# A change to a kernel

A Trainium2 kernel in raw Bass. Each change is traced through the code before it is run; then its result is given, and at the end why.

## The inputs

The reference program's inputs, by name, type and shape:

~~~text
x: float32 [4, 512, 512]
ctx_1024: float32 [4, 512, 256]
L0_xattn_Wq: float32 [128, 256]
L0_xattn_bq: float32 [128]
L0_xattn_Wk: float32 [128, 256]
L0_xattn_bk: float32 [128]
L0_ffn_gate_w: float32 [2048, 512]
L0_ffn_up_w: float32 [2048, 512]
L0_ffn_down_w: float32 [512, 2048]
~~~

## The kernel

This version passes the check below. Parts that the changes do not touch are left out, as marked.

~~~python
from contextlib import ExitStack, contextmanager
import concourse.bass as bass
from concourse import mybir
F32 = mybir.dt.float32
BF16 = mybir.dt.bfloat16
F16 = mybir.dt.float16
I32 = mybir.dt.int32
ALU = mybir.AluOpType
ACT = mybir.ActivationFunctionType
AX = mybir.AxisListType
P = 128
BLOCK = 32
FP8_MAX = 448.0
TINY = 1e-30
LN_EPS = 1e-5
MAGIC = float(2 ** 20)
MAGIC_FLOOR = 1.5 * 2 ** 14
EXPONENT_BITS = 0x7F800000
X_SCALE = float(2 ** 10)
ROOM = 64.0
TURN_STEPS = 20
SLOT_STEPS = 15
def xattn_ffn(nc, x, ctxT, wqT, bq, wkT, bk, gate_w, up_w, down_w, ident, out):
    B, L, H = x.shape
    C = ctxT.shape[1]
    I = gate_w.shape[0]
    LT = L // P
    HT = H // P
    CT = C // P
    IT = I // P
    CH = I // 512
    RT = B * LT
    UNIT = 2048
    GROUPS = UNIT // 512
    RING = LT
# ... lines 36 to 42 left out
    x1_dram = nc.dram_tensor("x1_dram", (RT, P, H), F32, kind="Internal").ap()
    with ExitStack() as stack:
        def sb(name, shape, dt):
            return stack.enter_context(nc.sbuf_tensor(name, shape, dt))
        def bank(name):
            return stack.enter_context(nc.psum_tensor(name, [P, 512], F32))
        def sem(name):
            return stack.enter_context(nc.semaphore(name))
        gu_hi = sb("gu_hi", [P, HT, 2, CH, 512], F16)
        gu_lo = sb("gu_lo", [P, HT, 2, CH, 512], F16)
        dn_hi = sb("dn_hi", [P, IT, H], F16)
        dn_lo = sb("dn_lo", [P, IT, H], F16)
        X = sb("X", [P, LT, H], F32)
        h = sb("h", [P, RING, UNIT], F32)
        W = [sb(f"W{k}", [P, UNIT], F32) for k in range(3)]
        absW = sb("absW", [P, UNIT], BF16)
        AT = sb("AT", [P, HT, 512], F32)
# ... lines 60 to 70 left out
        NB = UNIT // BLOCK
# ... lines 72 to 95 left out
        XB = H // BLOCK
# ... lines 97 to 104 left out
        XT = R1
# ... lines 106 to 109 left out
        hT = AT[:, :, :].bitcast(F16).rearrange("p g (a n) -> p g a n", a=2)
# ... lines 111 to 115 left out
        G = [bank(f"G{i}") for i in range(4)]
        TB = [bank(f"TB{i}") for i in range(2)]
        AB = [bank(f"AB{i}") for i in range(2)]
# ... lines 119 to 149 left out
        wd_ready = sem("wd_ready")
        turned = sem("turned")
        hi_ready = sem("hi_ready")
        rest_ready = sem("rest_ready")
        lo_ready = sem("lo_ready")
        xs_ready = sem("xs_ready")
        xr_ready = sem("xr_ready")
# ... lines 157 to 170 left out
        habs_ready = sem("habs_ready")
        hd_ready = sem("hd_ready")
        hhi_ready = sem("hhi_ready")
        hlo_ready = sem("hlo_ready")
        down_ready = sem("down_ready")
        down_taken = sem("down_taken")
        class Steps:
            def __init__(self, s):
                self.s, self.base, self.n, self.turn, self.each = s, 0, 0, 0, 0
            def done(self, instruction):
                instruction.then_inc(self.s, 1)
                self.n += 1
            @property
            def value(self):
                return self.turn * self.each + (self.base + self.n)
            def enter(self, turn, each):
                self.base, self.n, self.turn, self.each = self.base + self.n, 0, turn, each
            def leave(self, turns):
                assert self.n == self.each, (self.n, self.each)
                self.base, self.n, self.turn, self.each = self.base + turns * self.each, 0, 0, 0
        ROWS0 = 2
        def unit(b, k):
            return (0, 1, 3)[k] if isinstance(b, int) and b == 0 else 3 * b + (k + 1)
        UNITS = 3 * B + 1
        def rows0_half(half):
            return (rows0[:, half * UNIT // 2:(half + 1) * UNIT // 2], slice(half * NB // 2, (half + 1) * NB // 2))
        def group(u, g):
            return g % 2, 4 * u + g
        def unit_part(gu, dn, k, g, b):
            if k < 2:
                return gu[:, g, k, b, :]
            return dn[:, 4 * g:4 * g + 4, bass.ds(b * P, P)]
        FIRST, LAST = RING, RT - 1
        def run_slots(slot, fori):
            slot(FIRST, result=False)
            with fori(FIRST + 1, LAST) as r:
                slot(r)
            slot(LAST, last=True)
        TAIL = RT - RING
        def hidden_rows(j):
            return W[0 if isinstance(j, int) and j == TAIL else 1][:, :]
        def hidden_parts(j):
            which = 0 if isinstance(j, int) and j > TAIL and (j - TAIL) % 2 else 2
            return W[which][:, :].bitcast(F16).rearrange("p (a n) -> p a n", a=2)
        def down_bank(j):
            return AB[(j - TAIL + 1) % 2 if isinstance(j, int) and j >= TAIL else 0]
        def odown_of(j):
            return odown[:, j - TAIL + 1 if isinstance(j, int) and j >= TAIL else 0, :]
        block = stack.enter_context(nc.Block())
        @block.sync
        def _(sp):
            def load_unit(b, k):
                rows = (gate_rows, up_rows, down_rows)[k]
                dst = W[k][:, :] if k == 2 else W[k][:, :].rearrange("p (t n) -> p t n", n=H)
                sp.dma_start(dst, rows[b]).then_inc(w_in[k], 16)
            def store_rows(b):
                sp.wait_ge(xm_taken, LT * b + LT)
                sp.dma_start(x1_dram[bass.ds(b * LT, LT)].rearrange("t p h -> p t h"), X[:, :, :]).then_inc(x1_written, 16)
            def loads(b):
                sp.wait_ge(turned, group(unit(b - 1, 0), 4)[1])
                load_unit(b, 0)
                sp.wait_ge(xm_ready, LT * b)
                sp.dma_start(ctx_sb[:, :, :], ctx_cols[b]).then_inc(ctx_in, 16)
                store_rows(b - 1)
                sp.wait_ge(turned, group(unit(b - 1, 1), 4)[1])
                load_unit(b, 1)
                sp.wait_ge(x1_written, 16 * b)
                if isinstance(b, int):
                    sp.wait_ge(rows0_ready, LT)
                sp.dma_start(X[:, :, :], x_rows[b]).then_inc(x_in, 16)
                sp.wait_ge(turned, group(unit(b - 1, 2), 4)[1])
                load_unit(b, 2)
            sp.dma_start(ctx_sb[:, :, :], ctx_cols[0]).then_inc(ctx_in, 16)
            load_unit(0, 0)
            for dst, src in ((wq_sb[:, :, :], wqT.rearrange("(t p) d -> p t d", p=P)),
                             (wk_sb[:, :, :], wkT.rearrange("(t p) d -> p t d", p=P)),
                             (bq_sb[:, :], bq), (bk_sb[:, :], bk), (idf[:, :], ident)):
                sp.dma_start(dst, src).then_inc(consts_in, 16)
            sp.dma_start(X[:, :, :], x_rows[0]).then_inc(x_in, 16)
            load_unit(0, 1)
            load_unit(0, 2)
            loads(1)
            with sp.Fori(2, B) as b:
                loads(b)
            sp.wait_ge(turned, group(unit(B - 1, 0), 4)[1])
            sp.dma_start(row_in, x1_dram[FIRST]).then_inc(row_loaded, 16)
            store_rows(B - 1)
            sp.wait_ge(x1_written, 16 * B)
            def load_row(r):
                sp.dma_start(row_in, x1_dram[r]).then_inc(row_loaded, 16)
            def load_residual(j):
                sp.dma_start(row_out, x1_dram[j]).then_inc(residual_loaded, 16)
            def store_out(j):
                sp.wait_ge(down_taken, j + 1)
                sp.dma_start(out_rows[j], row_out).then_inc(out_written, 16)
                sp.wait_ge(out_written, 16 * (j + 1))
            load_residual(0)
            def next_row(r):
                sp.wait_ge(xnorm_ready, r - FIRST)
                load_row(r)
            next_row(FIRST + 1)
            with sp.Fori(FIRST + 2, RT) as r:
                next_row(r)
                store_out(r - (FIRST + 2))
                load_residual(r - (FIRST + 1))
            with sp.Fori(RT - FIRST - 2, RT - 1) as j:
                store_out(j)
                load_residual(j + 1)
            store_out(RT - 1)
        @block.gpsimd
        def _(pool):
            own = Steps(pool_step)
            def carry_wait(n):
                nc.gpsimd.tensor_tensor(pool_idle[:, n:n + 1], mhalf[:, 0:1], mhalf[:, 0:1], ALU.mult)
            def inverse_std(m, n, ready):
                own.done(nc.gpsimd.tensor_scalar(veps[:, 0:n], m[:, :, 1], LN_EPS, 1.0, ALU.add, ALU.mult))
                own.done(nc.gpsimd.tensor_scalar(nmean[:, 0:n], m[:, :, 0], -1.0, 0.0, ALU.mult, ALU.add))
                pool.wait_ge(pool_step, own.value)
                own.done(nc.gpsimd.tensor_tensor(rstd[:, 0:n], veps[:, 0:n], mhalf[:, 0:n], ALU.pow))
                pool.wait_ge(pool_step, own.value)
                nc.gpsimd.tensor_tensor(nmr[:, 0:n], nmean[:, 0:n], rstd[:, 0:n], ALU.mult).then_inc(ready, 1)
            def unit_max(b, k):
                pool.wait_ge(smax_ready, 3 * b + (k + 1))
                carry_wait(1 + k)
                nc.gpsimd.partition_all_reduce(umax[:, k:k + 1], smax[:, k:k + 1], P,
                                               bass.bass_isa.ReduceOp.max).then_inc(umax_ready, 1)
            own.done(nc.gpsimd.memset(mhalf[:, :], -0.5))
            pool.wait_ge(pool_step, own.value)
            unit_max(0, 0)
            pool.wait_ge(stats_ready, 1)
            inverse_std(mv, LT, rstd_ready)
            unit_max(0, 1)
            pool.wait_ge(stats_ready, 2)
            inverse_std(mv, LT, rstd_ready)
            unit_max(0, 2)
            with pool.Fori(1, B) as b:
                own.enter(b - 1, 3)
                unit_max(b, 0)
                pool.wait_ge(stats_ready, b + 2)
                carry_wait(0)
                inverse_std(mv, LT, rstd_ready)
                unit_max(b, 1)
                unit_max(b, 2)
                own.leave(B - 1)
            with pool.Fori(0, RT - FIRST) as n:
                own.enter(n, 3)
                pool.wait_ge(xs_ready, n + 1)
                carry_wait(0)
                inverse_std(xmv[:, :].unsqueeze(1), 1, xr_ready)
                own.leave(RT - FIRST)
        @block.tensor
        def _(pe):
            def turn4(dst, tiles):
                for j, t in enumerate(tiles):
                    last = pe.matmul(dst[:, j * P:(j + 1) * P], t, idf[:, :], is_transpose=True,
                                     start=(j == 0), stop=(j == 3))
                return last
            def turn_group(u, g, tiles):
                which, n = group(u, g)
                if not isinstance(n, int) or n >= 2:
                    pe.wait_ge(lo_ready, n - 1)
                turn4(TB[which], tiles).then_inc(turned, 1)
            def subtract_hi(u, g, hi):
                which, n = group(u, g)
                pe.wait_ge(hi_ready, n + 1)
                pe.matmul(TB[which][:, :], neg_id[:, :], hi, start=False, stop=True,
                          skip_group_check=True).then_inc(rest_ready, 1)
            def half_products(n, g, tile, chunk):
                dst = G[2 * n[0] + g]
                m = 0
                for j in range(HT):
                    for a, w in ((xT_hi, gu_hi), (xT_hi, gu_lo), (xT_lo, gu_hi)):
                        last = pe.matmul(dst[:, :], a[:, tile, j * P:(j + 1) * P], w[:, j, g, chunk, :],
                                         start=(m == 0), stop=(m == 3 * HT - 1))
                        m += 1
                last.then_inc((gate_ready, up_ready)[g], 1)
            def turn_unit(b, k):
                u = unit(b, k)
                pe.wait_ge(wd_ready, u + 1)
                for pair in range(GROUPS // 2):
                    for g in (2 * pair, 2 * pair + 1):
                        if k < 2:
                            tiles = [W[k][:, t * H + g * P:t * H + (g + 1) * P] for t in range(4)]
                        else:
                            tiles = [W[k][:, (4 * g + t) * P:(4 * g + t + 1) * P] for t in range(4)]
                        turn_group(u, g, tiles)
                    yield
                    for g in (2 * pair, 2 * pair + 1):
                        subtract_hi(u, g, unit_part(gu_hi, dn_hi, k, g, b))
                    yield
            def turn(b, attention=True, products=True):
                taken = 14 * b
                nothing = iter(())
                def half(r, g):
                    if products:
                        if r == 0 and g == 0:
                            pe.wait_ge(lo_ready, group(3 * b - 1, 4)[1])
                        if g == 0:
                            pe.wait_ge(h_ready, LT * b + (r - LT + 1))
                        half_products((r % 2,), g, r, b - 1)
                def attend(step, *args):
                    if attention:
                        step(*args)
                def project(i):
                    w = (wq_sb, wk_sb)[i]
                    pe.wait_ge(ctx_in, 16 * b + 16)
                    if not isinstance(b, int):
                        pe.wait_ge(xm_taken, LT * b + (i - 1))
                    for t in range(CT):
                        last = pe.matmul(AB[i][:, :], w[:, t, :], ctx_sb[:, t, :], start=(t == 0), stop=(t == CT - 1))
                    last.then_inc(att_ready, 1)
                def energies(nt):
                    pe.wait_ge(att_taken, taken + max(nt + 1, 2))
                    pe.matmul(AB[nt % 2][:, :], qT[:, nt * P:(nt + 1) * P], kT,
                              start=True, stop=True).then_inc(energy_ready, 1)
                def turn_probs(nt):
                    pe.wait_ge(att_taken, taken + (nt + 7))
                    pe.wait_ge(probs_ready, LT * b + (nt + 1))
                    turn4(AB[nt % 2], [probs[:, nt, j * P:(j + 1) * P] for j in range(HT)]).then_inc(att_ready, 1)
                def turn_rows(lt):
                    if lt < 2:
                        pe.wait_ge(att_taken, taken + (lt + 5))
                    else:
                        pe.wait_ge(xm_taken, LT * b + (lt - 1))
                    pe.wait_ge(xn_ready, LT * b + (lt + 1))
                    turn4(AB[lt % 2], [xn[:, lt % 2, j * P:(j + 1) * P] for j in range(HT)]).then_inc(att_ready, 1)
                def attend_rows(lt, tiles=range(HT)):
                    if tiles[0] == 0:
                        pe.wait_ge(att_taken, taken + max(lt + 11, 12))
                    for j in tiles:
                        last = pe.matmul(AB[lt % 2][:, :], XT[:, lt % 2, j * P:(j + 1) * P], AT[:, j, :],
                                         start=(j == 0), stop=(j == HT - 1))
                    if tiles[-1] == HT - 1:
                        last.then_inc(xm_ready, 1)
# ... lines 405 to 437 left out
                attend(turn_rows, 3)
                if not products:
                    next(gate)
                if not attention:
                    pe.wait_ge(xm_taken, RT)
                    turn_row(FIRST)
                half(3, 0)
                if products:
# ... lines 446 to 455 left out
                half(3, 1)
                for part in (gate, up):
                    for _ in part:
                        pass
            pe.wait_ge(consts_in, 80)
            pe.wait_ge(const_ready, 2)
            turn(0, products=False)
            for pair, (done, count) in enumerate(((rows0_d, 1), (wd_ready, ROWS0 + 1))):
                pe.wait_ge(done, count)
                for t in (2 * pair, 2 * pair + 1):
                    turn_group(ROWS0, t, [rows0[:, t * H + j * P:t * H + (j + 1) * P] for j in range(HT)])
                for t in (2 * pair, 2 * pair + 1):
                    subtract_hi(ROWS0, t, xT_hi[:, t, :])
            with pe.Fori(1, B) as b:
                turn(b)
            def turn_parts(bank, parts, tiles):
                for a in range(2):
                    for j, t in enumerate(tiles):
                        c = (4 * a + j) * P
                        last = pe.matmul(bank[:, :].bitcast(F16)[:, c:c + P], parts[:, a, t * P:(t + 1) * P], idh[:, :],
                                         is_transpose=True, start=(c == 0), stop=(c == 7 * P))
                return last
            def turn_row(r):
                pe.wait_ge(xlo_ready, r - (FIRST - 1))
                turn_parts(AB[1], x_parts, range(HT)).then_inc(x_turned, 1)
            turn(B, attention=False)
            def turn_hidden(j, g):
                which, n = group(j + UNITS, g)
                pe.wait_ge(lo_ready, n - 1)
                turn_parts(TB[which], hidden_parts(j), range(4 * g, 4 * g + 4)).then_inc(turned, 1)
            def down_group(j, g):
                pe.wait_ge(lo_ready, group(j + UNITS, g)[1] + 1)
                for k in range(4 * g, 4 * g + 4):
                    cols = slice((k - 4 * g) * P, (k - 4 * g + 1) * P)
                    for a, w in ((0, dn_hi), (0, dn_lo), (1, dn_hi)):
                        last = pe.matmul(down_bank(j)[:, :], hT[:, g, a, cols], w[:, k, :],
                                         start=(k == 0 and a == 0 and w is dn_hi), stop=(k == IT - 1 and a == 1))
                if g == 3:
                    last.then_inc(down_ready, 1)
            def slot(r, result=True, last=False):
                j = r - RING
                def products(c):
                    pe.wait_ge(h_ready, 4 * r + (c + 1))
                    half_products((c % 2,), 0, RING, c)
                    half_products((c % 2,), 1, RING, c)
                pe.wait_ge(xT_ready, r - (FIRST - 1))
                for c in range(3):
                    products(c)
                pe.wait_ge(hlo_ready, r - (RING - 1))
                turn_hidden(j, 0)
                turn_hidden(j, 1)
                products(3)
                if not last:
                    turn_row(r + 1)
                if result:
                    pe.wait_ge(down_taken, r - RING)
                down_group(j, 0)
                turn_hidden(j, 2)
                down_group(j, 1)
                turn_hidden(j, 3)
                down_group(j, 2)
                down_group(j, 3)
            run_slots(slot, pe.Fori)
            groups = [(j, g) for j in range(TAIL, RT) for g in range(GROUPS)]
            def turn_next(j, g):
                if g == 0:
                    pe.wait_ge(hlo_ready, j + 1)
                turn_hidden(j, g)
            turn_next(*groups[0])
            for n, (j, g) in enumerate(groups):
                if n + 1 < len(groups):
                    turn_next(*groups[n + 1])
                if g == 0 and j > TAIL:
                    pe.wait_ge(down_taken, j - 1)
                down_group(j, g)
        @block.scalar
        def _(act):
            def take(dst, src, ready, count, signal, func=ACT.Copy, **kw):
                act.wait_ge(ready, count)
                nc.scalar.activation(dst, src, func, **kw).then_inc(signal, 1)
            def split_unit(u, dst, as_tiles=False, at_once=2):
                for first in range(0, GROUPS, at_once):
                    for part, ready, signal in ((0, turned, hi_ready), (1, rest_ready, lo_ready)):
                        for g in range(first, first + at_once):
                            which, n = group(u, g)
                            src = TB[which][:, :]
                            if as_tiles:
                                src = src.rearrange("p (j n) -> p j n", n=P)
                            take(dst(part, g), src, ready, n + 1, signal)
                        yield
            def split_weight(b, k):
                return split_unit(unit(b, k), lambda part, g: unit_part(*((gu_hi, dn_hi), (gu_lo, dn_lo))[part], k, g, b),
                                  as_tiles=(k == 2))
            def unit_abs(u, v):
                if not isinstance(u, int) or u > 0:
                    act.wait_ge(wabs_used, u)
                act.wait_ge(wv_ready, u + 1)
                nc.scalar.activation(absW[:, :], v, ACT.Abs, scale=MAGIC).then_inc(wabs_ready, 1)
            def silu_of(n, pair, factor):
                act.wait_ge(gate_ready, n + 1)
                nc.scalar.activation(silu[:, pair, :], G[2 * pair][:, :], ACT.Silu,
                                     scale=factor).then_inc(silu_ready, 1)
            def turn(b, attention=True, products=True):
                nothing = iter(())
                def silu_tile(r):
                    if products:
                        if r == 0:
                            act.wait_ge(unscale_ready, b)
                        silu_of(LT * b + (r - LT), r % 2, now_unscale[:, 0:1])
                def attend(step, *args):
                    if attention:
                        step(*args)
                def take_projection(i):
                    take((qT, kT)[i], AB[i][:, :], att_ready, 10 * b + (i + 1), att_taken,
                         func=ACT.Identity, bias=(bq_sb, bk_sb)[i][:, 0:1])
                def exponentials(nt):
                    act.wait_ge(nmax_ready, LT * b + (nt + 1))
                    nc.scalar.activation(probs[:, nt, :], AB[nt % 2][:, :], ACT.Exp, bias=nmax[:, nt:nt + 1],
                                         accum_out=esum[:, nt:nt + 1]).then_inc(att_taken, 1)
                def take_probs(nt):
                    take(AT[:, :, nt * P:(nt + 1) * P], AB[nt % 2][:, :].rearrange("p (j n) -> p j n", n=P),
                         att_ready, 10 * b + (nt + 5), att_taken)
                def normalize(lt):
                    if lt == 0:
                        act.wait_ge(rstd_ready, b + 1 if isinstance(b, int) and b == 0 else b + 2)
                    nc.scalar.activation(xn[:, lt % 2, :], X[:, lt, :], ACT.Identity,
                                         scale=rstd[:, lt:lt + 1], bias=nmr[:, lt:lt + 1]).then_inc(xn_ready, 1)
                def take_rows(lt):
                    take(XT[:, lt % 2, :], AB[lt % 2][:, :], att_ready, 10 * b + (lt + (3 if lt < 2 else 7)), att_taken)
                down = split_weight(b - 1, 2) if products else nothing
                gate, up = (split_weight(b, 0), split_weight(b, 1)) if attention else (nothing, nothing)
                def abs_of(k):
                    if attention:
                        unit_abs(unit(b, k), W[k][:, :])
                if not attention:
                    silu_tile(0)
                    normalize_row(FIRST)
# ... lines 593 to 640 left out
                if products:
# ... lines 642 to 644 left out
                    next(up, None)
                else:
                    next(gate)
                    abs_of(1)
# ... lines 649 to 656 left out
            def normalize_rows0():
                act.wait_ge(rstd_ready, 2)
                for lt in range(LT):
                    nc.scalar.activation(rows0[:, lt * H:(lt + 1) * H], X[:, lt, :], ACT.Identity,
                                         scale=rstd[:, lt:lt + 1], bias=nmr[:, lt:lt + 1]).then_inc(rows0_ready, 1)
            def rows0_absolutes(half):
                ready, count, done = ((rows0_v, 1, rows0_abs), (wv_ready, ROWS0 + 1, wabs_ready))[half]
                act.wait_ge(wabs_used, ROWS0)
                act.wait_ge(ready, count)
                nc.scalar.activation(absW[:, half * UNIT // 2:(half + 1) * UNIT // 2], rows0_half(half)[0],
                                     ACT.Abs, scale=MAGIC).then_inc(done, 1)
            act.wait_ge(consts_in, 80)
            act.wait_ge(x_in, 16)
            turn(0, products=False)
            rows0_absolutes(1)
            for _ in split_unit(ROWS0, lambda part, t: (xT_hi, xT_lo)[part][:, t, :]):
                pass
            unit_abs(unit(0, 2), W[2][:, :])
            with act.Fori(1, B) as b:
                turn(b)
            def normalize_row(r):
                act.wait_ge(xr_ready, r - (FIRST - 1))
                nc.scalar.activation(xw, row_in, ACT.Identity,
                                     scale=rstd[:, 0:1], bias=nmr[:, 0:1]).then_inc(xnorm_ready, 1)
            def row_abs(r):
                act.wait_ge(xv_ready, r - (FIRST - 1))
                nc.scalar.activation(absX, xw, ACT.Abs, scale=MAGIC).then_inc(xabs_ready, 1)
            def row_hi(r):
                act.wait_ge(xd_ready, r - (FIRST - 1))
                nc.scalar.activation(x_parts[:, 0, :], xw, ACT.Copy).then_inc(xhi_ready, 1)
            def take_row(r):
                take(xT[:, :, RING, :], AB[1][:, :].bitcast(F16).rearrange("p (a n) -> p a n", a=2),
                     x_turned, r - (FIRST - 1), xT_ready)
            turn(B, attention=False)
            def hidden_abs(j):
                act.wait_ge(hv_ready, j + 1)
                nc.scalar.activation(absW[:, :], hidden_rows(j), ACT.Abs, scale=MAGIC).then_inc(habs_ready, 1)
            def hidden_hi(j, turned_before):
                act.wait_ge(hd_ready, j + 1)
                act.wait_ge(turned, 4 * turned_before + 4 * (UNITS + 1))
                nc.scalar.activation(hidden_parts(j)[:, 0, :], hidden_rows(j), ACT.Copy).then_inc(hhi_ready, 1)
            def take_hidden(j, g):
                which, n = group(j + UNITS, g)
                take(hT[:, g, :, :], TB[which][:, :].bitcast(F16).rearrange("p (a n) -> p a n", a=2),
                     turned, n + 1, lo_ready)
            def slot(r, result=True, last=False):
                j = r - RING
                hidden_abs(j)
                silu_of(4 * r, 0, unscale[:, 0, 0:1])
                hidden_hi(j, j - 1)
                silu_of(4 * r + 1, 1, unscale[:, 0, 1:2])
                if last:
                    hidden_abs(TAIL)
                else:
                    normalize_row(r + 1)
                silu_of(4 * r + 2, 0, unscale[:, 0, 2:3])
                take_hidden(j, 0)
                take_hidden(j, 1)
                if not last:
                    row_abs(r + 1)
                    row_hi(r + 1)
                silu_of(4 * r + 3, 1, unscale[:, 0, 3:4])
                if not last:
                    take_row(r + 1)
                take_hidden(j, 2)
                take_hidden(j, 3)
            run_slots(slot, act.Fori)
            hidden_hi(TAIL, TAIL - 1)
            take_hidden(TAIL, 0)
            hidden_abs(TAIL + 1)
            take_hidden(TAIL, 1)
            take_hidden(TAIL, 2)
            hidden_hi(TAIL + 1, TAIL - 1)
            take_hidden(TAIL, 3)
            for j in range(TAIL + 1, RT):
                take_hidden(j, 0)
                if j + 1 < RT:
                    hidden_abs(j + 1)
                take_hidden(j, 1)
                take_hidden(j, 2)
                if j + 1 < RT:
                    hidden_hi(j + 1, j - 1)
                take_hidden(j, 3)
        @block.vector
        def _(dve):
            own = Steps(dve_step)
            def carry_wait():
                dve.tensor_copy(dve_idle[:, :], bq_sb[:, :])
            def then(instruction):
                own.done(instruction)
                dve.wait_ge(dve_step, own.value)
            def blocks(t):
                return t.rearrange("p (b k) -> p b k", k=BLOCK)
            def each_block(s):
                return s.unsqueeze(2).broadcast_to([P, s.shape[1], BLOCK])
            def block_scales(src, am, sc):
                then(dve.tensor_reduce(am, blocks(src), AX.X, ALU.max, apply_absolute_value=True))
                then(dve.tensor_scalar(sc, am, 1.0 / FP8_MAX, TINY, ALU.mult, ALU.max))
            def power_of_two(p2, rp2, largest):
                then(dve.tensor_scalar(p2.bitcast(I32), largest.bitcast(I32), EXPONENT_BITS, None, ALU.bitwise_and))
                then(dve.reciprocal(rp2, p2))
            def round_e4m3(v, av, read=None):
                then(dve.scalar_tensor_tensor(v, av, MAGIC_FLOOR, v, ALU.max, ALU.add))
                last = dve.scalar_tensor_tensor(v, av, MAGIC_FLOOR, v, ALU.max, ALU.subtract)
                if read is None:
                    then(last)
                else:
                    last.then_inc(read[0], 1)
                    dve.wait_ge(*read)
            def row_stats(n):
                for lt in range(LT):
                    last = dve.bn_stats(stats[:, lt, :], X[:, lt, :])
                then(last)
                if not isinstance(n, int):
                    carry_wait()
                for lt in range(LT):
                    last = dve.bn_aggr(mv[:, lt, :], stats[:, lt, :])
                last.then_inc(stats_ready, 1)
            def unit_scale(b, k):
                dve.wait_ge(w_in[k], 16 * b + 16)
                then(dve.tensor_reduce(amax[:, :], blocks(W[k][:, :]), AX.X, ALU.max, apply_absolute_value=True))
                yield
                then(dve.tensor_scalar(scale[:, k, :], amax[:, :], 1.0 / FP8_MAX, TINY, ALU.mult, ALU.max))
                dve.tensor_reduce(smax[:, k:k + 1], scale[:, k, :], AX.X, ALU.max).then_inc(smax_ready, 1)
                then(dve.reciprocal(rscale[:, :], scale[:, k, :]))
                dve.tensor_tensor(blocks(W[k][:, :]), blocks(W[k][:, :]), each_block(rscale[:, :]),
                                  ALU.mult).then_inc(wv_ready, 1)
                yield
# ... lines 785 to 798 left out
            def all_of(steps):
                for _ in steps:
                    pass
            def hidden_of(n, pair, dst, factor):
                dve.wait_ge(silu_ready, n + 1)
                dve.wait_ge(up_ready, n + 1)
                dve.scalar_tensor_tensor(dst, G[2 * pair + 1][:, :], factor, silu[:, pair, :],
                                         ALU.mult, ALU.mult).then_inc(h_ready, 1)
            def keep_unscale(b):
                dve.wait_ge(h_ready, LT * b + 2)
                if not isinstance(b, int):
                    carry_wait()
                dve.tensor_copy(now_unscale[:, :], unscale[:, 0:2, bass.ds(b, 1)]).then_inc(unscale_ready, 1)
                dve.wait_ge(unscale_ready, b + 1)
            def turn(b, attention=True, products=True):
                def hidden_tile(r):
                    if products:
                        hidden_of(LT * b + (r - LT), r % 2, h[:, r, bass.ds((b - 1) * 512, 512)], now_unscale[:, 1:2])
                def add_attention(lt):
                    dve.wait_ge(xm_ready, LT * b + (lt + 1))
                    dve.tensor_tensor(X[:, lt, :], X[:, lt, :], AB[lt % 2][:, :], ALU.add).then_inc(xm_taken, 1)
                def row_max(nt):
                    dve.wait_ge(energy_ready, LT * b + (nt + 1))
                    dve.tensor_reduce(nmax[:, nt:nt + 1], AB[nt % 2][:, :], AX.X, ALU.max, negate=True).then_inc(nmax_ready, 1)
                def divide_rows():
                    dve.wait_ge(att_taken, 14 * b + 6)
                    then(dve.reciprocal(rsum[:, :], esum[:, :]))
                    for nt in range(LT):
                        dve.tensor_scalar(probs[:, nt, :], probs[:, nt, :], rsum[:, nt:nt + 1], None,
                                          ALU.mult).then_inc(probs_ready, 1)
# ... lines 829 to 898 left out
            down = turn(0, products=False)
            for half, ready in enumerate((rows0_v, wv_ready)):
                dve.wait_ge(rows0_ready, 2 * half + 2)
                rows, cols = rows0_half(half)
                block_scales(rows, xamax[:, cols], xscale[:, cols])
                dve.tensor_scalar(dscale[:, cols], xscale[:, cols], -X_SCALE, None, ALU.mult)
                then(dve.reciprocal(rscale[:, cols], xscale[:, cols]))
                dve.tensor_tensor(blocks(rows), blocks(rows), each_block(rscale[:, cols]), ALU.mult).then_inc(ready, 1)
            for half, (abs_ready, count, done) in enumerate(((rows0_abs, 1, rows0_d), (wabs_ready, ROWS0 + 1, wd_ready))):
                rows, cols = rows0_half(half)
                dve.wait_ge(abs_ready, count)
                round_e4m3(rows, absW[:, half * UNIT // 2:(half + 1) * UNIT // 2],
                           (wabs_used, ROWS0 + 1) if half else None)
                dve.tensor_tensor(blocks(rows), blocks(rows), each_block(dscale[:, cols]), ALU.mult).then_inc(done, 1)
            dve.wait_ge(wd_ready, ROWS0 + 1)
            keep_unscale(0)
# ... lines 915 to 920 left out
            def stats_of_row(r):
                dve.wait_ge(row_loaded, 16 * (r - (FIRST - 1)))
                then(dve.bn_stats(xstats[:, :], row_in))
                if not isinstance(r, int):
                    carry_wait()
                dve.bn_aggr(xmv[:, :], xstats[:, :]).then_inc(xs_ready, 1)
            def scale_row(r):
                dve.wait_ge(xnorm_ready, r - (FIRST - 1))
                block_scales(xw, xamax[:, 0:XB], xscale[:, 0:XB])
                dve.tensor_scalar(xdscale[:, :], xscale[:, 0:XB], -X_SCALE, None, ALU.mult)
                then(dve.reciprocal(xrscale[:, :], xscale[:, 0:XB]))
                dve.tensor_tensor(blocks(xw), blocks(xw), each_block(xrscale[:, :]), ALU.mult).then_inc(xv_ready, 1)
            def round_row(r):
                dve.wait_ge(xabs_ready, r - (FIRST - 1))
                round_e4m3(xw, absX)
                dve.tensor_tensor(blocks(xw), blocks(xw), each_block(xdscale[:, :]), ALU.mult).then_inc(xd_ready, 1)
            def row_lo(r):
                dve.wait_ge(xhi_ready, r - (FIRST - 1))
                dve.tensor_tensor(x_parts[:, 1, :], xw, x_parts[:, 0, :], ALU.subtract).then_inc(xlo_ready, 1)
            def hidden_lo(j):
                dve.wait_ge(hhi_ready, j + 1)
                parts = hidden_parts(j)
                dve.tensor_tensor(parts[:, 1, :], hidden_rows(j), parts[:, 0, :], ALU.subtract).then_inc(hlo_ready, 1)
            def scale_hidden(j):
                rows = h[:, j % RING, :]
                hw = hidden_rows(j)
                then(dve.tensor_reduce(amax[:, :], blocks(rows), AX.X, ALU.max, apply_absolute_value=True))
                yield
                then(dve.tensor_scalar(scale[:, 0, :], amax[:, :], 1.0 / FP8_MAX, TINY, ALU.mult, ALU.max))
                then(dve.tensor_reduce(smax[:, 0:1], scale[:, 0, :], AX.X, ALU.max))
                power_of_two(hpow2[:, :], hrpow2[:, :], smax[:, 0:1])
                dve.tensor_scalar(dscale[:, :], scale[:, 0, :], hrpow2[:, 0:1], -ROOM, ALU.mult, ALU.mult)
                then(dve.reciprocal(rscale[:, :], scale[:, 0, :]))
                if not isinstance(j, int) or j not in (0, TAIL):
                    dve.wait_ge(hlo_ready, j)
                dve.tensor_tensor(blocks(hw), blocks(rows), each_block(rscale[:, :]), ALU.mult).then_inc(hv_ready, 1)
                yield
            def round_hidden(j):
                hw = hidden_rows(j)
                dve.wait_ge(habs_ready, j + 1)
                round_e4m3(hw, absW[:, :])
                then(dve.tensor_scalar(odown_of(j), unscale[:, 2, :], hpow2[:, 0:1], 1.0 / ROOM, ALU.mult, ALU.mult))
                dve.tensor_tensor(blocks(hw), blocks(hw), each_block(dscale[:, :]), ALU.mult).then_inc(hd_ready, 1)
            def result_of(j):
                dve.wait_ge(residual_loaded, 16 * j + 16)
                dve.wait_ge(down_ready, j + 1)
                for n in range(HT):
                    cols = slice(n * P, (n + 1) * P)
                    last = dve.scalar_tensor_tensor(row_out[:, cols], down_bank(j)[:, cols], odown_of(j)[:, n:n + 1],
                                                    row_out[:, cols], ALU.mult, ALU.add)
                last.then_inc(down_taken, 1)
            turn(B, attention=False)
            def slot(r, result=True, last=False):
                def chunk(c):
                    hidden_of(4 * r + c, c % 2, h[:, r % RING, c * 512:(c + 1) * 512], unscale[:, 1, c:c + 1])
                if result:
                    result_of(r - (RING + 1))
                    dve.wait_ge(down_taken, r - RING)
                round_hidden(r - RING)
                if not last:
                    stats_of_row(r + 1)
                chunk(0)
                hidden_lo(r - RING)
                chunk(1)
                if last:
                    all_of(scale_hidden(TAIL))
                    round_hidden(TAIL)
                    chunk(2)
                    hidden_lo(TAIL)
                    all_of(scale_hidden(TAIL + 1))
                    chunk(3)
                else:
                    scale_row(r + 1)
                    chunk(2)
                    round_row(r + 1)
                    row_lo(r + 1)
                    chunk(3)
                    all_of(scale_hidden(r - (RING - 1)))
            @contextmanager
            def fori(first, end):
                with dve.Fori(first, end) as r:
                    own.enter(r - first, SLOT_STEPS)
                    yield r
                    own.leave(end - first)
            run_slots(slot, fori)
            first = scale_hidden(TAIL + 2)
            next(first)
            round_hidden(TAIL + 1)
            result_of(TAIL - 1)
            hidden_lo(TAIL + 1)
            next(first)
            second = scale_hidden(TAIL + 3)
            next(second)
            result_of(TAIL)
            round_hidden(TAIL + 2)
            hidden_lo(TAIL + 2)
            result_of(TAIL + 1)
            next(second)
            round_hidden(TAIL + 3)
            hidden_lo(TAIL + 3)
            result_of(TAIL + 2)
            result_of(TAIL + 3)
def kernel(x, ctx_1024, L0_xattn_Wq, L0_xattn_bq, L0_xattn_Wk, L0_xattn_bk, L0_ffn_gate_w, L0_ffn_up_w, L0_ffn_down_w):
    import numpy as np
    import concourse.bacc as bacc
    from concourse.bass_utils import run_bass_kernel_spmd
    arrays = {
        "x": np.ascontiguousarray(x),
        "ctxT": np.ascontiguousarray(np.transpose(ctx_1024, (0, 2, 1))),
        "wqT": np.ascontiguousarray(np.transpose(L0_xattn_Wq)),
        "bq": np.ascontiguousarray(np.reshape(L0_xattn_bq, (-1, 1))),
        "wkT": np.ascontiguousarray(np.transpose(L0_xattn_Wk)),
        "bk": np.ascontiguousarray(np.reshape(L0_xattn_bk, (-1, 1))),
        "gate_w": np.ascontiguousarray(L0_ffn_gate_w),
        "up_w": np.ascontiguousarray(L0_ffn_up_w),
        "down_w": np.ascontiguousarray(L0_ffn_down_w),
        "ident": np.eye(P, dtype=np.float32),
    }
    nc = bacc.Bacc("TRN2", target_bir_lowering=False, num_devices=1)
    args = [nc.dram_tensor(f"in_{n}", a.shape, mybir.dt.from_np(a.dtype), kind="ExternalInput").ap()
            for n, a in arrays.items()]
    out = nc.dram_tensor("out_y", arrays["x"].shape, F32, kind="ExternalOutput").ap()
    xattn_ffn(nc, *args, out)
    r = run_bass_kernel_spmd(nc, [{f"in_{n}": a for n, a in arrays.items()}], core_ids=[0])
    return r.results[0]["out_y"]
~~~

## The check

Each version is built for the chip and then run in the instruction-level simulator with its race detector on. The run must end, and the outputs must be finite and agree with the reference within bounds. A version can fail by a data race, a semaphore race, a deadlock, NaN or inf, wrong values, a read of memory that it has not written, or a refusal by the build. The simulator fills memory that was never written with NaN and refuses most reads of bytes that still belong to an earlier tile. The race detector takes semaphore waits and drains, with what follows from them, as order. Queue order serves between TensorE's matmuls and transposes, except in the row-tile case below; on another engine it does not order a compute instruction's write after an earlier compute instruction's read, whatever the distance. It also counts as data races, when nothing orders them, two engines on one PSUM bank and 32-partition quadrant, reads included; two matmuls from different row tiles of one tiling mode into one bank and quadrant; and two Pool instructions in which different Q7 cores both read or both write the same 16 partitions, the cores being counted from each operand's start partition. A wait on an engine's compute instruction covers its earlier compute instructions. Most reads of SBUF or PSUM bytes last written under another tensor's name are refused, padding included.

## Change 1, to the kernel above

~~~diff
--- before.py
+++ after.py
@@ -196,6 +196,9 @@
             return (rows0[:, half * UNIT // 2:(half + 1) * UNIT // 2], slice(half * NB // 2, (half + 1) * NB // 2))
         def group(u, g):
             return g % 2, 4 * u + g
+        TAIL = RT - RING
+        def splits(u, g):
+            return group(u, g)[1] - (4 * TAIL if isinstance(u, int) and u >= UNITS else 0)
         def unit_part(gu, dn, k, g, b):
             if k < 2:
                 return gu[:, g, k, b, :]
@@ -206,12 +209,9 @@
             with fori(FIRST + 1, LAST) as r:
                 slot(r)
             slot(LAST, last=True)
-        TAIL = RT - RING
         def hidden_rows(j):
-            return W[0 if isinstance(j, int) and j == TAIL else 1][:, :]
-        def hidden_parts(j):
-            which = 0 if isinstance(j, int) and j > TAIL and (j - TAIL) % 2 else 2
-            return W[which][:, :].bitcast(F16).rearrange("p (a n) -> p a n", a=2)
+            return W[(0, 1, 2, 0)[j - TAIL] if isinstance(j, int) and j >= TAIL else 1][:, :]
+        hidden_parts = W[2][:, :].bitcast(F16).rearrange("p (a n) -> p a n", a=2)
         def down_bank(j):
             return AB[(j - TAIL + 1) % 2 if isinstance(j, int) and j >= TAIL else 0]
         def odown_of(j):
@@ -332,7 +332,7 @@
                 turn4(TB[which], tiles).then_inc(turned, 1)
             def subtract_hi(u, g, hi):
                 which, n = group(u, g)
-                pe.wait_ge(hi_ready, n + 1)
+                pe.wait_ge(hi_ready, splits(u, g) + 1)
                 pe.matmul(TB[which][:, :], neg_id[:, :], hi, start=False, stop=True,
                           skip_group_check=True).then_inc(rest_ready, 1)
             def half_products(n, g, tile, chunk):
@@ -482,16 +482,18 @@
             def turn_hidden(j, g):
                 which, n = group(j + UNITS, g)
                 pe.wait_ge(lo_ready, n - 1)
-                turn_parts(TB[which], hidden_parts(j), range(4 * g, 4 * g + 4)).then_inc(turned, 1)
+                turn_parts(TB[which], hidden_parts, range(4 * g, 4 * g + 4)).then_inc(turned, 1)
+            def down_pass(j, g, passes):
+                for k in range(4 * g, 4 * g + 4):
+                    cols = slice((k - 4 * g) * P, (k - 4 * g + 1) * P)
+                    for a, w in passes:
+                        last = pe.matmul(down_bank(j)[:, :], hT[:, g, a, cols], (dn_hi, dn_lo)[w][:, k, :],
+                                         start=(k == 0 and a == 0 and w == 0), stop=(k == IT - 1 and a == 1))
+                if g == 3 and (1, 0) in passes:
+                    last.then_inc(down_ready, 1)
             def down_group(j, g):
                 pe.wait_ge(lo_ready, group(j + UNITS, g)[1] + 1)
-                for k in range(4 * g, 4 * g + 4):
-                    cols = slice((k - 4 * g) * P, (k - 4 * g + 1) * P)
-                    for a, w in ((0, dn_hi), (0, dn_lo), (1, dn_hi)):
-                        last = pe.matmul(down_bank(j)[:, :], hT[:, g, a, cols], w[:, k, :],
-                                         start=(k == 0 and a == 0 and w is dn_hi), stop=(k == IT - 1 and a == 1))
-                if g == 3:
-                    last.then_inc(down_ready, 1)
+                down_pass(j, g, ((0, 0), (0, 1), (1, 0)))
             def slot(r, result=True, last=False):
                 j = r - RING
                 def products(c):
@@ -505,11 +507,11 @@
                 turn_hidden(j, 0)
                 turn_hidden(j, 1)
                 products(3)
-                if not last:
-                    turn_row(r + 1)
                 if result:
                     pe.wait_ge(down_taken, r - RING)
                 down_group(j, 0)
+                if not last:
+                    turn_row(r + 1)
                 turn_hidden(j, 2)
                 down_group(j, 1)
                 turn_hidden(j, 3)
@@ -519,15 +521,23 @@
             groups = [(j, g) for j in range(TAIL, RT) for g in range(GROUPS)]
             def turn_next(j, g):
                 if g == 0:
-                    pe.wait_ge(hlo_ready, j + 1)
-                turn_hidden(j, g)
-            turn_next(*groups[0])
+                    pe.wait_ge(hd_ready, j + 1)
+                hw = hidden_rows(j)
+                turn_group(j + UNITS, g, [hw[:, (4 * g + t) * P:(4 * g + t + 1) * P] for t in range(4)])
             for n, (j, g) in enumerate(groups):
+                if n == 0:
+                    turn_next(j, g)
+                    subtract_hi(j + UNITS, g, hT[:, g, 0, :])
+                if g == 0 and j > TAIL:
+                    pe.wait_ge(down_taken, j - 1)
+                down_pass(j, g, ((0, 0), (0, 1)))
                 if n + 1 < len(groups):
                     turn_next(*groups[n + 1])
-                if g == 0 and j > TAIL:
-                    pe.wait_ge(down_taken, j - 1)
-                down_group(j, g)
+                pe.wait_ge(lo_ready, group(j + UNITS, g)[1] + 1)
+                down_pass(j, g, ((1, 0),))
+                if n + 1 < len(groups):
+                    following = groups[n + 1]
+                    subtract_hi(following[0] + UNITS, following[1], hT[:, following[1], 0, :])
         @block.scalar
         def _(act):
             def take(dst, src, ready, count, signal, func=ACT.Copy, **kw):
@@ -541,7 +551,7 @@
                             src = TB[which][:, :]
                             if as_tiles:
                                 src = src.rearrange("p (j n) -> p j n", n=P)
-                            take(dst(part, g), src, ready, n + 1, signal)
+                            take(dst(part, g), src, ready, splits(u, g) + 1 if part else n + 1, signal)
                         yield
             def split_weight(b, k):
                 return split_unit(unit(b, k), lambda part, g: unit_part(*((gu_hi, dn_hi), (gu_lo, dn_lo))[part], k, g, b),
@@ -691,10 +701,10 @@
             def hidden_abs(j):
                 act.wait_ge(hv_ready, j + 1)
                 nc.scalar.activation(absW[:, :], hidden_rows(j), ACT.Abs, scale=MAGIC).then_inc(habs_ready, 1)
-            def hidden_hi(j, turned_before):
+            def hidden_hi(j):
                 act.wait_ge(hd_ready, j + 1)
-                act.wait_ge(turned, 4 * turned_before + 4 * (UNITS + 1))
-                nc.scalar.activation(hidden_parts(j)[:, 0, :], hidden_rows(j), ACT.Copy).then_inc(hhi_ready, 1)
+                act.wait_ge(turned, 4 * j + 4 * UNITS)
+                nc.scalar.activation(hidden_parts[:, 0, :], hidden_rows(j), ACT.Copy).then_inc(hhi_ready, 1)
             def take_hidden(j, g):
                 which, n = group(j + UNITS, g)
                 take(hT[:, g, :, :], TB[which][:, :].bitcast(F16).rearrange("p (a n) -> p a n", a=2),
@@ -703,7 +713,7 @@
                 j = r - RING
                 hidden_abs(j)
                 silu_of(4 * r, 0, unscale[:, 0, 0:1])
-                hidden_hi(j, j - 1)
+                hidden_hi(j)
                 silu_of(4 * r + 1, 1, unscale[:, 0, 1:2])
                 if last:
                     hidden_abs(TAIL)
@@ -721,22 +731,11 @@
                 take_hidden(j, 2)
                 take_hidden(j, 3)
             run_slots(slot, act.Fori)
-            hidden_hi(TAIL, TAIL - 1)
-            take_hidden(TAIL, 0)
-            hidden_abs(TAIL + 1)
-            take_hidden(TAIL, 1)
-            take_hidden(TAIL, 2)
-            hidden_hi(TAIL + 1, TAIL - 1)
-            take_hidden(TAIL, 3)
-            for j in range(TAIL + 1, RT):
-                take_hidden(j, 0)
-                if j + 1 < RT:
-                    hidden_abs(j + 1)
-                take_hidden(j, 1)
-                take_hidden(j, 2)
-                if j + 1 < RT:
-                    hidden_hi(j + 1, j - 1)
-                take_hidden(j, 3)
+            for j in range(TAIL, RT):
+                split = split_unit(j + UNITS, lambda part, g: hT[:, g, part, :], at_once=1)
+                for step, _ in enumerate(split):
+                    if step == (0, 2, 2, -1)[j - TAIL]:
+                        hidden_abs(j + 1)
         @block.vector
         def _(dve):
             own = Steps(dve_step)
@@ -939,9 +938,9 @@
                 dve.tensor_tensor(x_parts[:, 1, :], xw, x_parts[:, 0, :], ALU.subtract).then_inc(xlo_ready, 1)
             def hidden_lo(j):
                 dve.wait_ge(hhi_ready, j + 1)
-                parts = hidden_parts(j)
-                dve.tensor_tensor(parts[:, 1, :], hidden_rows(j), parts[:, 0, :], ALU.subtract).then_inc(hlo_ready, 1)
-            def scale_hidden(j):
+                dve.tensor_tensor(hidden_parts[:, 1, :], hidden_rows(j), hidden_parts[:, 0, :],
+                                  ALU.subtract).then_inc(hlo_ready, 1)
+            def scale_hidden(j, turned_before=None):
                 rows = h[:, j % RING, :]
                 hw = hidden_rows(j)
                 then(dve.tensor_reduce(amax[:, :], blocks(rows), AX.X, ALU.max, apply_absolute_value=True))
@@ -951,7 +950,9 @@
                 power_of_two(hpow2[:, :], hrpow2[:, :], smax[:, 0:1])
                 dve.tensor_scalar(dscale[:, :], scale[:, 0, :], hrpow2[:, 0:1], -ROOM, ALU.mult, ALU.mult)
                 then(dve.reciprocal(rscale[:, :], scale[:, 0, :]))
-                if not isinstance(j, int) or j not in (0, TAIL):
+                if turned_before is not None:
+                    dve.wait_ge(turned, 4 * turned_before + 4 * (UNITS + 1))
+                elif not isinstance(j, int):
                     dve.wait_ge(hlo_ready, j)
                 dve.tensor_tensor(blocks(hw), blocks(rows), each_block(rscale[:, :]), ALU.mult).then_inc(hv_ready, 1)
                 yield
@@ -986,7 +987,6 @@
                     all_of(scale_hidden(TAIL))
                     round_hidden(TAIL)
                     chunk(2)
-                    hidden_lo(TAIL)
                     all_of(scale_hidden(TAIL + 1))
                     chunk(3)
                 else:
@@ -1003,21 +1003,18 @@
                     yield r
                     own.leave(end - first)
             run_slots(slot, fori)
-            first = scale_hidden(TAIL + 2)
+            first = scale_hidden(TAIL + 2, turned_before=TAIL - 1)
             next(first)
             round_hidden(TAIL + 1)
             result_of(TAIL - 1)
-            hidden_lo(TAIL + 1)
             next(first)
-            second = scale_hidden(TAIL + 3)
+            second = scale_hidden(TAIL + 3, turned_before=TAIL)
             next(second)
             result_of(TAIL)
             round_hidden(TAIL + 2)
-            hidden_lo(TAIL + 2)
+            next(second)
             result_of(TAIL + 1)
-            next(second)
             round_hidden(TAIL + 3)
-            hidden_lo(TAIL + 3)
             result_of(TAIL + 2)
             result_of(TAIL + 3)
 def kernel(x, ctx_1024, L0_xattn_Wq, L0_xattn_bq, L0_xattn_Wk, L0_xattn_bk, L0_ffn_gate_w, L0_ffn_up_w, L0_ffn_down_w):
~~~

### Trace

1. Hunks in order.
 - `TAIL` moves up, and `splits(u, g)` is new: a group number less `4 * TAIL` for tail units.
 - `hidden_rows` uses W[0], W[1], W[2], W[0] for the four tail rows and W[1] otherwise. `hidden_parts` is always W[2].
 - `subtract_hi` waits on `hi_ready` by `splits`.
 - `down_pass` is factored out of `down_group`. In the slot, `turn_row(r + 1)` moves behind `down_group(j, 0)`.
 - The PE tail now uses fp32 transposes into TB, `subtract_hi`, and separate hi and lo passes.
 - ACT: the `rest_ready` count changes, `hidden_hi` loses an argument, and the tail becomes `split_unit(..., at_once=1)` plus `hidden_abs`.
 - DVE: tail `hidden_lo` calls go, `scale_hidden` takes `turned_before`, the `hlo_ready` wait stays only for symbolic j, and the tail is reordered.

2. Sizes. `half_products` over `CH` chunks against B turns, with h_ready reaching 4r at r = RING, is consistent with LT = 4, CH = 4 and B = 4. Then RT = 16, TAIL = 12, UNITS = 13, HT = 4, IT = 16.

3. Do the `splits` counts match the increments? Units 0..12, rows0 included, each give 4 increments of hi_ready and rest_ready: 52. Hidden rows 0..11 use `take_hidden`, which increments only lo_ready. For row 12, g = 0: group = 4*25 = 100, splits = 100 - 48 = 52, wait 53, which is met by that group's own increment. Row 15, g = 3: 115 - 48 = 67, wait 68, the last one. lo_ready and turned receive one per group throughout and keep n + 1. Weight units have u ≤ 12, or are symbolic, so nothing is subtracted. The counts agree.

4. TB banks in the tail. `turn_group` waits `lo_ready >= n - 1`, so group n-2 on the same bank has been read out. ACT reads hi after `turned`, PE subtracts after `hi_ready`, and ACT reads lo after `rest_ready`. At iteration n, PE turns n+1 into the other bank. The first transpose has start, and its fp32 transposes set the bits (the Trainium skill's PSUM page names only narrow-output transposes as the exception), so the `start=False` subtraction adds -hi onto hw^T. This closes for both accumulation and collisions.

5. hT contents and reuse. `hT[:, g, part, :]` is [P,512] fp16, matching both the TB source and the moving operand. Hi passes of group n follow `subtract_hi(n)`, which waited for hi_ready. Lo passes follow `lo_ready >= n + 1`. Overwrite: group n+4 is turned after every pass of group n has been issued on PE, and ACT's write waits for that `turned`. For (12,0), the transpose follows all of `down_group(11, 3)`. Matmuls complete in program order, as the TensorE page states, so the reads are finished.

6. Accumulation in `down_pass`. Start occurs only at k = 0, a = 0, w = 0, the first matmul issued for the row. The lo pass comes later with start false. `down_ready` fires only in the pass containing (1,0) at g = 3, once per row, on the last matmul. All three products are present for each k. Banks are AB[1], AB[0], AB[1], AB[0]. Row 13 waits down_taken ≥ 12, so row 11 has left AB[0]. Row 14 waits ≥ 13, so row 12 has left AB[1]. Row 12's AB[1] was last read by `take_row`, which the xT_ready wait in the last slot covers.

7. Is the moved `turn_row` part of a cycle? In slot r, `down_group(j, 0)` needs lo_ready from `take_hidden(j, 0)`, which ACT issues before `row_abs`. `take_row` on ACT then waits for x_turned, and PE reaches `turn_row` without needing ACT's later `take_hidden(j, 2)`. DVE's `row_lo` needs only `row_hi`, which is earlier on ACT. The down_taken wait is served at the start of DVE's slot. AB[1] and AB[0] are different banks. x_parts is rewritten by ACT only after `take_row` saw x_turned. No cycle, no overlap.

8. Is W[1] unguarded now that integer j has no `hlo_ready` wait? Cases are j = 1 in slot(FIRST) and j = 13 in the last slot. The previous row in W[1] is j-1 = 0, or 11. ACT's reads are covered by hidden_lo's `wait_ge(hhi_ready, j + 1)`. DVE's own read in `hidden_lo` is followed by several `then(...)`, the nearest being `then(dve.reciprocal(rscale...))` before the write. That self-wait covers earlier DVE instructions, `hidden_lo` included. PE never reads W[1] before row 13. The order exists without hlo_ready.

9. W[2] for row 14. The last readers of the old parts are the transposes of row 11. `turned_before=TAIL - 1` gives turned ≥ 44 + 56 = 100, all groups through number 99, which is (11,3). W[0] for row 15: turned ≥ 48 + 56 = 104, through (12,3). ACT's abs read of W[0] is covered by round_hidden(12)'s habs wait. Row 12 in W[0] has no wait, and no tail parts live there any more. Its earlier uses lie partly in left-out code (turn, unit_round), but that write stands at the same place as before, and PE's last weight reads precede the turned and hlo chain.

10. absW and the small tiles. abs(13) waits hv_ready 14, issued after round_hidden(12). abs(14) waits 15, after round_hidden(13). abs(15) waits 16, after round_hidden(14), because `next(second)` follows it. hpow2, dscale and rscale for row 15 are written in that second half, after round_hidden(14)'s last use and behind `then` waits. odown columns are 1 to 4, all distinct. Only amax is written early, and its reader was already waited for.

11. Tail deadlock walk.
 - PE turns (12,0) after hd 13. ACT takes hi and runs abs(13), with hv 14 already given. DVE does round(13), result(11), scale(14), amax(15), then waits down_ready 13.
 - PE in (12,3) turns (13,0) on hd 14, already given, and finishes row 12. At row 13, down_taken ≥ 12 comes from result(11).
 - ACT at row 13 step 2 runs abs(14), with hv 15 given. DVE does result(12), round(14), scale(15) (turned 104 met), result(13).
 - PE at (13,3) needs hd 15, given before result(13). Row 14 needs down_taken 13, from result(12).
 - abs(15) runs at row 14 step 2 and round(15) follows result(13). PE at (14,3) needs hd 16, then row 15 needs down_taken 14, from result(13).
 - Index -1 at row 15 never matches one of the eight steps. No cycle.

12. Loop accounting and values. Symbolic slots keep the same `then` count, so `SLOT_STEPS` = 15 holds. `hidden_hi` waits 4j + 52, equal to the old 4(j-1) + 56. Fp32 transpose followed by hi/lo splitting gives the same parts as splitting before transposing. Fp32 W against `idf`, and fp16 hi against `neg_id`, are the forms used for weights and are legal.

13. Weighing. No fault was found. The riskiest new access is the write of row 14 into W[2], over parts that PE transposes; `dve.wait_ge(turned, 4 * turned_before + 4 * (UNITS + 1))` closes it. Next is W[1] without hlo_ready, closed by the `then` on the reciprocal. The forecast is a pass, with a small remainder for left-out lines.

Verdict before the run: it passes the check (chance of passing: 90 in 100).

### Result

The version passed the check.

## Why change 1 passed

A near version deadlocked:

~~~text
DeadlockException: Deadlock detected!
simulate(): machine quiescent with 64 timeline(s) still parked — deadlock:
  core 0 I-1760: parked on SemWait { wait: SyncWait { sync_type: semaphore, id: 135, ant_name: Some("hi_ready"), wait_mode: sem_ge_imm, wait_value: Some(101), wait_reg: None }, receive_overhead_ns: 29 }
  core 0 I-1780: parked on Devic
~~~

From that version to this one:

~~~diff
--- before.py
+++ after.py
@@ -197,4 +197,7 @@
         def group(u, g):
             return g % 2, 4 * u + g
+        TAIL = RT - RING
+        def splits(u, g):
+            return group(u, g)[1] - (4 * TAIL if isinstance(u, int) and u >= UNITS else 0)
         def unit_part(gu, dn, k, g, b):
             if k < 2:
@@ -207,5 +210,4 @@
                 slot(r)
             slot(LAST, last=True)
-        TAIL = RT - RING
         def hidden_rows(j):
             return W[(0, 1, 2, 0)[j - TAIL] if isinstance(j, int) and j >= TAIL else 1][:, :]
@@ -331,5 +333,5 @@
             def subtract_hi(u, g, hi):
                 which, n = group(u, g)
-                pe.wait_ge(hi_ready, n + 1)
+                pe.wait_ge(hi_ready, splits(u, g) + 1)
                 pe.matmul(TB[which][:, :], neg_id[:, :], hi, start=False, stop=True,
                           skip_group_check=True).then_inc(rest_ready, 1)
@@ -550,5 +552,5 @@
                             if as_tiles:
                                 src = src.rearrange("p (j n) -> p j n", n=P)
-                            take(dst(part, g), src, ready, n + 1, signal)
+                            take(dst(part, g), src, ready, splits(u, g) + 1 if part else n + 1, signal)
                         yield
             def split_weight(b, k):
~~~

The place most easily broken is the count on `hi_ready` and `rest_ready` once the tail returns to hi/lo splitting. Both semaphores rise only in `split_unit` and `subtract_hi`. The rows before the tail go through `take_hidden`, which signals only `lo_ready`, so `TAIL` rows of four groups add nothing to them, while `group(u, g)[1]` keeps counting those groups.

The near version waited `pe.wait_ge(hi_ready, n + 1)`. For the first tail group, `group(TAIL + UNITS, 0)` gives 4 * 25 = 100, so it waited for 101. By then hi_ready had 52 increments from the 13 units, plus one for this group: 53. The message shows exactly that wait, `hi_ready` with `wait_value: Some(101)`, parked for ever. ACT's wait on `rest_ready` had the same offset, as its `n + 1` shows; the printed part of the message does not reach it.

In this version `splits` subtracts `4 * TAIL` = 48, so the waits ask for 53, and for 68 at the last group, which equals 52 + 16. The first part in `split_unit` still waits on `turned` by `n + 1`, which is right, because `turned` also rises in `turn_hidden`. The deciding rule comes from the code: a wait must be reachable by the increments issued. The message confirms it.

The trace in hindsight. The forecast was right. Step 3 decided it: 52 increments, first tail wait 53, last 68, and `turned` and `lo_ready` left at n + 1. Those numbers recount correctly, and the near version's message confirms the 101 that would stand without `splits`. One sentence is too wide: step 8 says that PE never reads W[1] before row 13, but `turn_unit` transposes the up weights out of `W[k]` with k = 1. It holds for hidden rows only, since PE takes those before the tail from `hidden_parts` in W[2], and the conclusion of step 8 stands. Step 2 inferred the sizes, and the message's 101 agrees with UNITS + TAIL = 25. Step 9 rested partly on left-out code for the earlier uses of W[0]; the simulator pass settles that doubt for the check, though not for a chip.

To carry over. When later work starts using a semaphore again after a stretch that does not increment it, recount each wait from that semaphore's own increments, separately from semaphores that kept rising through the stretch.
